# A change to a kernel

A Trainium2 kernel in raw Bass. Each change is traced through the code before it is run; then its result is given, and at the end why.

## The inputs

From the reference program:

~~~python
kernel_name = 'mk_adj_resnorm_d1_adj_r2_04b736'
_drawn_inputs = setup_inputs
def setup_inputs(seed: int=0):
    np.random.seed(seed)
    _w = jnp.asarray
    def _rec_inputs():
        import jax
        import jax.numpy as jnp
        _gk = jax.random.key(seed)
        x = 7.22e-05 + 1 * jax.random.normal(jax.random.fold_in(_gk, 1), (16, 512, 256), jnp.float32)
        _w = (1.0 + jnp.arange(512, dtype=jnp.float32)) ** (-0.5)
        _w = _w / _w.mean()
        _pij = jnp.clip(0.00390625 * _w[:, None] * _w[None, :], 0.0, 1.0)
        _a = jax.random.uniform(jax.random.fold_in(_gk, 2), (512, 512)) < _pij
        _a = jnp.logical_or(_a, jnp.swapaxes(_a, -1, -2))
        _a = jnp.logical_or(_a, jnp.eye(512, dtype=bool))
        _af = _a.astype(jnp.float32)
        _af = _af * jax.random.uniform(jax.random.fold_in(_gk, 3), (512, 512), jnp.float32, 0.05, 0.00390622)
        adj = _af
        return (x, adj)
    x, adj = _rec_inputs()
    def _L0_gnn_setup():
        import jax, jax.numpy as jnp
        import numpy as np
        B, N, D, T = (64, 128, 256, 3)
        def _lin(v, W, b):
            return jnp.einsum('...i,oi->...o', v, W) + b
        key = jax.random.key(seed)
        ks = jax.random.split(key, 12)
        s2 = 1.0 / np.sqrt(2 * D)
        s1 = 1.0 / np.sqrt(D)
        return {'x': jax.random.normal(ks[0], (B, N, D), jnp.float32), 'in_mat': jax.random.uniform(ks[1], (N, N), jnp.float32) / N, 'out_mat': jax.random.uniform(ks[2], (N, N), jnp.float32) / N, 'w3_w': jax.random.normal(ks[3], (D, 2 * D), jnp.float32) * s2, 'w3_b': jnp.zeros((D,), jnp.float32), 'u3_w': jax.random.normal(ks[4], (D, D), jnp.float32) * s1, 'u3_b': jnp.zeros((D,), jnp.float32), 'w4_w': jax.random.normal(ks[5], (D, 2 * D), jnp.float32) * s2, 'w4_b': jnp.zeros((D,), jnp.float32), 'w5_w': jax.random.normal(ks[6], (D, 2 * D), jnp.float32) * s2, 'w5_b': jnp.zeros((D,), jnp.float32), 'u5_w': jax.random.normal(ks[7], (D, D), jnp.float32) * s1, 'u5_b': jnp.zeros((D,), jnp.float32)}
    _L0_gnn_all = _L0_gnn_setup()
    _L0_gnn_in = {k: v for k, v in _L0_gnn_all.items() if k in ('w3_w', 'w3_b', 'u3_w', 'u3_b', 'w4_w', 'w4_b', 'w5_w', 'w5_b', 'u5_w', 'u5_b')}
    del _L0_gnn_all
    return {'x': x, 'adj': adj, 'L0_gnn_w3_w': _L0_gnn_in['w3_w'], 'L0_gnn_w3_b': _L0_gnn_in['w3_b'], 'L0_gnn_u3_w': _L0_gnn_in['u3_w'], 'L0_gnn_u3_b': _L0_gnn_in['u3_b'], 'L0_gnn_w4_w': _L0_gnn_in['w4_w'], 'L0_gnn_w4_b': _L0_gnn_in['w4_b'], 'L0_gnn_w5_w': _L0_gnn_in['w5_w'], 'L0_gnn_w5_b': _L0_gnn_in['w5_b'], 'L0_gnn_u5_w': _L0_gnn_in['u5_w'], 'L0_gnn_u5_b': _L0_gnn_in['u5_b']}
def setup_inputs(seed=0):
    import zlib
    import numpy as np
    out = dict(_drawn_inputs(seed))
    spreads = {'L0_gnn_w3_b': (0.0, 0.462),
     'L0_gnn_u3_b': (0.0, 0.409),
     'L0_gnn_w4_b': (0.0, 0.8),
     'L0_gnn_w5_b': (0.0, 0.1),
     'L0_gnn_u5_b': (0.0, 0.1)}
    factors = {'L0_gnn_w3_w': 3.969, 'L0_gnn_w4_w': 8.0}
    for name, (base, spread) in spreads.items():
        noise = np.random.default_rng([zlib.crc32(name.encode()), seed]).standard_normal(out[name].shape)
        drawn = base * np.exp(spread * noise) if base else spread * noise
        out[name] = jnp.asarray(drawn.astype(out[name].dtype))
    for name, factor in factors.items():
        out[name] = (out[name] * factor).astype(out[name].dtype)
    return out
~~~

## The kernel

This version passes the check below.

~~~python
from contextlib import ExitStack
import concourse.bass as bass
from concourse import mybir
def gated_graph_steps_kernel(nc: bass.Bass, x, adj, w3_w, w3_b, u3_w, u3_b, w4_w, w4_b,
                             w5_w, w5_b, u5_w, u5_b, out):
    F32 = mybir.dt.float32
    F32R = mybir.dt.float32r
    ALU = mybir.AluOpType
    ACT = mybir.ActivationFunctionType
    P = 128
    B, N, D = x.shape
    STEPS = 3
    SLOTS = 2
    PAIRS = B // SLOTS
    UNITS = STEPS * SLOTS
    NT = N // P
    DT = D // P
    HALVES = 2
    EPS = 1e-5
    WARM_UPS = 14
    LAST_STEP = UNITS - SLOTS
    NORMALISED_IN = (1, 2)
    QUAD = 32
    QUADS = P // QUAD
    MOVES = QUADS
    assert NT == QUADS and DT == HALVES and N == 512 and PAIRS >= 3
    def half(p, k, j):
        return 2 * UNITS * p + (2 * k + j + 1)
    def part(p, s, j):
        return 2 * SLOTS * p + (2 * s + j + 1)
    def once(p, s):
        return SLOTS * p + (s + 1)
    def summed(p, s, t):
        return SLOTS * NT * p + (NT * s + t + 1)
    def stored(p):
        return 16 * (p + 1)
    def moved(p, k):
        return 16 * MOVES * STEPS * p + 16 * MOVES * (k // SLOTS + 1)
    def x_moved(p):
        return 16 * MOVES * (p + 1)
    ctx = ExitStack()
    with ctx:
        def sb(name, shape, dt=F32):
            return ctx.enter_context(nc.sbuf_tensor(name, shape, dt))
        def sem(name):
            return ctx.enter_context(nc.semaphore(name))
        adjT_hi = sb("adjT_hi", [P, NT, N], F32R)
        adjT_lo = sb("adjT_lo", [P, NT, N], F32R)
        WEIGHTS = ("u3", "w4", "w3", "w5", "u5")
        wT_hi = {w: sb(f"{w}T_hi", [P, DT, D], F32R) for w in WEIGHTS}
        wT_lo = {w: sb(f"{w}T_lo", [P, DT, D], F32R) for w in WEIGHTS}
        BIASES = ("w3", "w4", "w5", "u3", "u5")
        bias_in = sb("bias_in", [P, len(BIASES), DT])
        bias = sb("bias", [P, 3, DT])
        ident = sb("ident", [P, P])
        minus_half = sb("minus_half", [P, NT])
        table_scratch = sb("table_scratch", [P, 1])
        x_in = [sb(f"x_in{s}", [P, NT, D]) for s in range(SLOTS)]
        x_mixed = [sb(f"x_mixed{s}", [P, NT, D]) for s in range(SLOTS)]
        x_res = [sb(f"x_res{s}", [P, NT, D]) for s in range(SLOTS)]
        x_blocks = [sb(f"x_blocks{s}", [P, NT * D]) for s in range(SLOTS)]
        h_blocks = [sb(f"h_blocks{s}", [P, NT * D]) for s in range(SLOTS)]
        nat = [sb(f"nat{s}", [P, NT * D]) for s in range(SLOTS)]
        nat_hi = [sb(f"nat_hi{s}", [P, NT * D], F32R) for s in range(SLOTS)]
        nat_lo = [sb(f"nat_lo{s}", [P, NT * D], F32R) for s in range(SLOTS)]
        hT = [sb(f"hT{s}", [P, DT, N]) for s in range(SLOTS)]
        hT_hi = [sb(f"hT_hi{s}", [P, DT, N], F32R) for s in range(SLOTS)]
        hT_lo = [sb(f"hT_lo{s}", [P, DT, N], F32R) for s in range(SLOTS)]
        y = [sb(f"y{s}", [P, NT, D]) for s in range(SLOTS)]
        stats = [sb(f"stats{s}", [P, NT, 6]) for s in range(SLOTS)]
        moments = [sb(f"moments{s}", [P, NT, 2]) for s in range(SLOTS)]
        var_eps = [sb(f"var_eps{s}", [P, NT]) for s in range(SLOTS)]
        rstd = [sb(f"rstd{s}", [P, NT]) for s in range(SLOTS)]
        last_stats = sb("last_stats", [P, NT, HALVES, 6])
        aT_hi = sb("aT_hi", [P, DT, N], F32R)
        aT_lo = sb("aT_lo", [P, DT, N], F32R)
        u_sb = sb("u_sb", [P, DT, N])
        r_sb = sb("r_sb", [P, DT, N])
        z_sb = sb("z_sb", [P, DT, N])
        v_sb = sb("v_sb", [P, DT, N])
        rh = sb("rh", [P, DT, N])
        rh_hi = sb("rh_hi", [P, DT, N], F32R)
        rh_lo = sb("rh_lo", [P, DT, N], F32R)
        change = sb("change", [P, DT, N])
        old_product = x_mixed[1][:, :, :].rearrange("p (d t) i -> p d (t i)", d=DT)
        adj_in = sb("adj_in", [P, NT, N])
        w_in = {"w3": v_sb, "w4": r_sb, "w5": z_sb,
                "u3": change[:, 0, :].rearrange("p (t d) -> p t d", t=DT),
                "u5": change[:, 1, :].rearrange("p (t d) -> p t d", t=DT)}
        w_sum = {"w4": rh[:, 0, :].rearrange("p (t d) -> p t d", t=DT),
                 "w3": rh[:, 1, :].rearrange("p (t d) -> p t d", t=DT),
                 "w5": u_sb[:, 0, :].rearrange("p (t d) -> p t d", t=DT)}
        w_nat = {**w_sum, "u3": w_in["u3"], "u5": w_in["u5"]}
        banks = [ctx.enter_context(nc.psum_tensor(f"bank{i}", [P, N], F32)) for i in range(8)]
        u_bank, ra_bank, z_bank, v_bank = banks[0:2], banks[2:4], banks[4:6], banks[6:8]
        PREP = [("adj", 0, 4), ("adj", 1, 5), ("adj", 2, 6), ("adj", 3, 7),
                ("u3", 0, 4), ("w4", 0, 5), ("w3", 0, 6), ("w5", 0, 7), ("u5", 0, 4)]
        SPLIT = {what: q + 1 for q, (what, i, bank) in enumerate(PREP)}
        x_loaded = [sem(f"x_loaded{s}") for s in range(SLOTS)]
        x_mixed_loaded = [sem(f"x_mixed_loaded{s}") for s in range(SLOTS)]
        x_kept = [sem(f"x_kept{s}") for s in range(SLOTS)]
        hT_moved = [sem(f"hT_moved{s}") for s in range(SLOTS)]
        nat_moved = [sem(f"nat_moved{s}") for s in range(SLOTS)]
        y_stored = [sem(f"y_stored{s}") for s in range(SLOTS)]
        adj_loaded = [sem(f"adj_loaded{j}") for j in range(HALVES)]
        w_loaded = {w: sem(f"{w}_loaded") for w in WEIGHTS}
        bias_loaded = sem("bias_loaded")
        prep_done = sem("prep_done")
        u_done = sem("u_done")
        r_done = sem("r_done")
        z_done = sem("z_done")
        v_done = sem("v_done")
        a_done = sem("a_done")
        last_transposed = sem("last_transposed")
        prep_hi = sem("prep_hi")
        u_copied = sem("u_copied")
        r_ready = sem("r_ready")
        z_ready = sem("z_ready")
        v_ready = sem("v_ready")
        rh_hi_ready = sem("rh_hi_ready")
        h_hi_ready = sem("h_hi_ready")
        nat_hi_ready = sem("nat_hi_ready")
        a_hi_ready = sem("a_hi_ready")
        w_added = sem("w_added")
        prep_lo = sem("prep_lo")
        bias_ready = sem("bias_ready")
        r_summed = sem("r_summed")
        z_summed = sem("z_summed")
        rh_ready = sem("rh_ready")
        rh_lo_ready = sem("rh_lo_ready")
        diff_ready = sem("diff_ready")
        change_ready = sem("change_ready")
        h_ready = sem("h_ready")
        h_blocks_ready = sem("h_blocks_ready")
        x_blocks_ready = sem("x_blocks_ready")
        h_lo_ready = sem("h_lo_ready")
        nat_lo_ready = sem("nat_lo_ready")
        a_lo_ready = sem("a_lo_ready")
        moments_ready = sem("moments_ready")
        var_ready = sem("var_ready")
        y_ready = sem("y_ready")
        new_part_ready = sem("new_part_ready")
        last_y_summed = sem("last_y_summed")
        last_y_ready = sem("last_y_ready")
        scratch_ready = sem("scratch_ready")
        ident_zero = sem("ident_zero")
        ident_ready = sem("ident_ready")
        exponent_ready = sem("exponent_ready")
        y_summed = sem("y_summed")
        old_product_ready = sem("old_product_ready")
        old_part_ready = sem("old_part_ready")
        rstd_ready = sem("rstd_ready")
        x_rows = x.rearrange("b (t p) d -> b p t d", p=P)
        x_mixed_rows = x.rearrange("b (p t) d -> b p t d", p=P)
        out_rows = out.rearrange("b (t p) d -> b p t d", p=P)
        HALF = NT * D // HALVES
        def flat_half(t, j):
            return t[:, j * HALF:(j + 1) * HALF]
        def by_quads(t, j):
            return t[:, :].rearrange("p (c a i) -> p a c i", a=QUADS, i=QUAD)[:, 2 * j:2 * j + 2]
        def nat_half(t, j):
            return t[:, :].rearrange("p (a c i) -> p a c i", a=QUADS, i=QUAD)[:, 2 * j:2 * j + 2]
        def residual_rows(s, t):
            h_rows = nat[s][:, :].rearrange("p (a t d i) -> p t d a i", a=QUADS, t=NT, d=DT)
            x_row, y_row = (n[s][:, t, :].rearrange("p (d a i) -> p d a i", d=DT, a=QUADS)
                            for n in (x_res, y))
            return y_row, h_rows[:, t], x_row
        def flat(t):
            return t[:, :, :].rearrange("p t d -> p (t d)")
        block = ctx.enter_context(nc.Block())
        @block.sync
        def _(sp):
            def move_h(p, k):
                s = k % SLOTS
                sp.wait_ge(h_blocks_ready, half(p, k, 1))
                for a in range(QUADS):
                    sp.dma_start(nat[s][:, a * D:(a + 1) * D],
                                 h_blocks[s][a * QUAD:(a + 1) * QUAD, :].rearrange("j (b x) -> j b x", b=QUADS)
                                 ).then_inc(nat_moved[s], 16)
            def move_x(p, s):
                sp.wait_ge(x_blocks_ready, part(p, s, 1))
                for q in range(QUADS):
                    sp.dma_start(hT[s][:, :, q * P:(q + 1) * P],
                                 x_blocks[s][q * QUAD:(q + 1) * QUAD, :].rearrange("i (a d n) -> i a d n",
                                                                                  a=QUADS, d=DT)
                                 ).then_inc(hT_moved[s], 16)
            adj_rows = adj.rearrange("(t p) m -> p t m", p=P)
            columns = N // HALVES
            sp.dma_start(adj_in[:, :, 0:columns], adj_rows[:, :, 0:columns]).then_inc(adj_loaded[0], 16)
            sp.dma_start(x_in[0][:, :, :], x_rows[0]).then_inc(x_loaded[0], 16)
            sp.dma_start(adj_in[:, :, columns:N], adj_rows[:, :, columns:N]).then_inc(adj_loaded[1], 16)
            sp.dma_start(x_mixed[0][:, :, :], x_mixed_rows[0]).then_inc(x_mixed_loaded[0], 16)
            for w, src in (("u3", u3_w), ("w4", w4_w)):
                sp.dma_start(w_in[w][:, :, :], src.rearrange("(t p) i -> p t i", p=P)).then_inc(w_loaded[w], 16)
            move_x(0, 0)
            sp.dma_start(x_in[1][:, :, :], x_rows[1]).then_inc(x_loaded[1], 16)
            sp.dma_start(x_mixed[1][:, :, :], x_mixed_rows[1]).then_inc(x_mixed_loaded[1], 16)
            move_x(0, 1)
            def store(p, s):
                sp.wait_ge(y_ready, once(p, s))
                sp.dma_start(out_rows[SLOTS * p + s], y[s][:, :, :]).then_inc(y_stored[s], 16)
            def pair(p, first, last):
                for k in range(UNITS - 1 if last else UNITS):
                    move_h(p, k)
                    if k == 0:
                        if not first:
                            sp.wait_ge(y_summed, summed(p - 1, 1, NT - 1))
                        for s in range(SLOTS):
                            sp.wait_ge(x_loaded[s], 16 * p + 16)
                            sp.dma_start(x_res[s][:, :, :], x_in[s][:, :, :]).then_inc(x_kept[s], 16)
                    if k >= LAST_STEP and not last:
                        move_x(p + 1, k % SLOTS)
                    if k < LAST_STEP and not last:
                        if k == 0:
                            sp.wait_ge(nat_lo_ready, half(p, 1, 1))
                            sp.wait_ge(x_blocks_ready, part(p, 1, 1))
                            for s in range(SLOTS):
                                sp.wait_ge(x_kept[s], 16 * p + 16)
                        s = k % SLOTS
                        row = SLOTS * p + (SLOTS + s)
                        if k < SLOTS:
                            sp.dma_start(x_mixed[s][:, :, :], x_mixed_rows[row]).then_inc(x_mixed_loaded[s], 16)
                        else:
                            sp.dma_start(x_in[s][:, :, :], x_rows[row]).then_inc(x_loaded[s], 16)
                    if k in NORMALISED_IN and not first:
                        store(p - 1, NORMALISED_IN.index(k))
            pair(0, True, False)
            with sp.Fori(1, PAIRS - 1) as p:
                pair(p, False, False)
            pair(PAIRS - 1, False, True)
            store(PAIRS - 1, 0)
            for i in range(HALVES):
                tiles = slice(i * NT // HALVES, (i + 1) * NT // HALVES)
                sp.wait_ge(last_y_ready, i + 1)
                sp.dma_start(out_rows[B - 1][:, tiles, :], y[1][:, tiles, :]).then_inc(y_stored[1], 16)
            sp.wait_ge(y_stored[0], stored(PAIRS))
            sp.wait_ge(y_stored[1], stored(PAIRS) + 16)
        @block.gpsimd
        def _(pool):
            nc.gpsimd.memset(table_scratch[:, :], 0.0).then_inc(scratch_ready, 1)
            for s in range(SLOTS):
                pool.sem_inc(y_stored[s], 16)
            nc.gpsimd.memset(ident[:, :], 0.0).then_inc(ident_zero, 1)
            pool.wait_ge(ident_zero, 1)
            nc.gpsimd.affine_select(out=ident[:, :], in_=ident[:, :], compare_op=ALU.not_equal, fill=1.0, base=0,
                                    pattern=[[-1, P]], channel_multiplier=1).then_inc(ident_ready, 1)
            pool.wait_ge(adj_loaded[1], 16)
            for w, src in (("w3", w3_w), ("w5", w5_w), ("u5", u5_w)):
                pool.dma_start(w_in[w][:, :, :], src.rearrange("(t p) i -> p t i", p=P)).then_inc(w_loaded[w], 16)
            for i, src in enumerate((w3_b, w4_b, w5_b, u3_b, u5_b)):
                pool.dma_start(bias_in[:, i, :], src.rearrange("(t p) -> p t", p=P),
                               allow_slow_non_contiguous=True).then_inc(bias_loaded, 16)
            nc.gpsimd.memset(minus_half[:, :], -0.5).then_inc(exponent_ready, 1)
            pool.wait_ge(exponent_ready, 1)
            def residual(p, s):
                pool.wait_ge(y_stored[s], stored(p))
                pool.wait_ge(x_kept[s], 16 * p + 16)
                pool.wait_ge(nat_moved[s], moved(p, LAST_STEP + s))
                for t in range(NT):
                    nc.gpsimd.tensor_tensor(*residual_rows(s, t), ALU.add).then_inc(y_summed, 1)
            def inverse_deviation(p, s):
                pool.wait_ge(var_ready, once(p, s))
                nc.gpsimd.tensor_tensor(rstd[s][:, :], var_eps[s][:, :], minus_half[:, :],
                                        ALU.pow).then_inc(rstd_ready, 1)
            with pool.Fori(0, PAIRS - 1) as p:
                for s in range(SLOTS):
                    inverse_deviation(p, s)
            p = PAIRS - 1
            residual(p, 0)
            for j in range(HALVES):
                pool.wait_ge(z_ready, half(p, UNITS - 1, j))
                nc.gpsimd.tensor_tensor(old_product[:, j, :], z_sb[:, j, :], hT[1][:, j, :],
                                        ALU.mult).then_inc(old_product_ready, 1)
                pool.wait_ge(old_product_ready, j + 1)
                nc.gpsimd.tensor_tensor(hT[1][:, j, :], hT[1][:, j, :], old_product[:, j, :],
                                        ALU.subtract).then_inc(old_part_ready, 1)
            for s in range(SLOTS):
                inverse_deviation(p, s)
        @block.tensor
        def _(pe):
            def product(bank, w_hi, w_lo, m_hi, m_lo, first, last):
                nc.tensor.matmul(bank[:, :], w_hi, m_hi, start=first, stop=False)
                nc.tensor.matmul(bank[:, :], w_hi, m_lo, start=False, stop=False)
                return nc.tensor.matmul(bank[:, :], w_lo, m_hi, start=False, stop=last)
            def weigh(bank, w, j, m_hi, m_lo, first=True, last=True):
                for d in range(DT):
                    cols = slice(j * P, (j + 1) * P)
                    done = product(bank, wT_hi[w][:, d, cols], wT_lo[w][:, d, cols], m_hi[:, d, :], m_lo[:, d, :],
                                   first and d == 0, last and d == DT - 1)
                return done
            def adjacency(p, k, j, first=False):
                s = k % SLOTS
                if not first:
                    pe.wait_ge(r_ready, half(p, k - 1, j))
                for t in range(NT):
                    if j == 0 and first and t % (NT // HALVES) == 0:
                        pe.wait_ge(nat_lo_ready, half(p, k, t // (NT // HALVES)))
                    elif j == 0 and t == 0:
                        pe.wait_ge(nat_lo_ready, half(p, k, 1))
                    if j == 0 and first:
                        pe.wait_ge(prep_lo, t + 1)
                    hi, lo = (n[s][:, t * D + j * P:t * D + (j + 1) * P] for n in (nat_hi, nat_lo))
                    done = product(ra_bank[j], hi, lo, adjT_hi[:, t, :], adjT_lo[:, t, :], t == 0, t == NT - 1)
                done.then_inc(a_done, 1)
            def prepare(q):
                what, i, bank = PREP[q]
                if what == "adj":
                    tiles = [adj_in[:, t, i * P:(i + 1) * P] for t in range(NT)]
                else:
                    tiles = [w_nat[what][:, t, d * P:(d + 1) * P] for d in range(DT) for t in range(DT)]
                for n, tile in enumerate(tiles):
                    done = nc.tensor.transpose(banks[bank][:, n * P:(n + 1) * P], tile, ident[:, :])
                done.then_inc(prep_done, 1)
            pe.wait_ge(ident_ready, 1)
            for _ in range(WARM_UPS):
                nc.tensor.transpose(v_bank[0][:, 0:P], ident[:, :], ident[:, :])
            for q in range(NT):
                pe.wait_ge(adj_loaded[q // (NT // HALVES)], 16)
                prepare(q)
            for j in range(HALVES):
                adjacency(0, 0, j, first=True)
            for q in range(NT, len(PREP)):
                w = PREP[q][0]
                if w in w_sum:
                    pe.wait_ge(w_added, 1 + list(w_sum).index(w))
                else:
                    pe.wait_ge(w_loaded[w], 16)
                if w == "u5":
                    pe.wait_ge(prep_lo, SPLIT["u3"])
                prepare(q)
            def pair(p, last):
                for k in range(UNITS):
                    s = k % SLOTS
                    pe.wait_ge(h_lo_ready, half(p, k, 1))
                    for j in range(HALVES):
                        weigh(u_bank[j], "u3", j, hT_hi[s], hT_lo[s]).then_inc(u_done, 1)
                    pe.wait_ge(a_lo_ready, half(p, k, 1))
                    if k == 0:
                        pe.wait_ge(prep_lo, len(PREP))
                    for j in range(HALVES):
                        weigh(ra_bank[j], "w4", j, aT_hi, aT_lo).then_inc(r_done, 1)
                    if k > 0:
                        pe.wait_ge(z_ready, half(p, k - 1, 1))
                    for j in range(HALVES):
                        weigh(z_bank[j], "w3", j, aT_hi, aT_lo).then_inc(z_done, 1)
                    if k > 0:
                        pe.wait_ge(v_ready, half(p, k - 1, 1))
                    for j in range(HALVES):
                        weigh(v_bank[j], "w5", j, aT_hi, aT_lo, last=False)
                    pe.wait_ge(rh_lo_ready, half(p, k, 1))
                    for j in range(HALVES):
                        weigh(v_bank[j], "u5", j, rh_hi, rh_lo, first=False).then_inc(v_done, 1)
                    if k < UNITS - 1 or not last:
                        for j in range(HALVES):
                            adjacency(p, k + 1, j)
                if last:
                    for j in range(HALVES):
                        pe.wait_ge(h_ready, half(p, UNITS - 1, j))
                        for t in range(NT):
                            done = nc.tensor.transpose(u_bank[j][:, t * P:(t + 1) * P],
                                                       hT[1][:, j, t * P:(t + 1) * P], ident[:, :])
                        done.then_inc(last_transposed, 1)
                else:
                    pe.wait_ge(z_ready, half(p, UNITS - 1, 1))
                    pe.wait_ge(v_ready, half(p, UNITS - 1, 1))
            with pe.Fori(0, PAIRS - 1) as p:
                pair(p, False)
            pair(PAIRS - 1, True)
        @block.scalar
        def _(act):
            def state_hi(p, k, s, j):
                nc.scalar.copy(hT_hi[s][:, j, :], hT[s][:, j, :]).then_inc(h_hi_ready, 1)
            def x_state_hi(p, s):
                act.wait_ge(hT_moved[s], x_moved(p))
                for j in range(HALVES):
                    state_hi(p, s, s, j)
            def new_rows(p, s):
                act.wait_ge(x_loaded[s], 16 * p + 16)
                for j in range(HALVES):
                    nc.scalar.copy(flat_half(nat_hi[s], j), flat_half(flat(x_in[s]), j)).then_inc(nat_hi_ready, 1)
            def a_high(p, k, j):
                act.wait_ge(a_done, half(p, k, j))
                nc.scalar.copy(aT_hi[:, j, :], ra_bank[j][:, :]).then_inc(a_hi_ready, 1)
            def load_table():
                nc.scalar.activation(table_scratch[:, :], table_scratch[:, :], ACT.Sigmoid)
            act.wait_ge(scratch_ready, 1)
            load_table()
            for q, (what, i, bank) in enumerate(PREP):
                if q == NT // HALVES:
                    new_rows(0, 0)
                if what == "u3":
                    a_high(0, 0, 0)
                    a_high(0, 0, 1)
                if what == "w4":
                    x_state_hi(0, 0)
                act.wait_ge(prep_done, q + 1)
                dst = adjT_hi[:, i, :] if what == "adj" else flat(wT_hi[what])
                nc.scalar.copy(dst, banks[bank][:, :]).then_inc(prep_hi, 1)
            act.wait_ge(prep_lo, len(PREP))
            def pair(p, last):
                def candidate(k):
                    for j in range(HALVES):
                        act.wait_ge(v_done, half(p, k, j))
                        nc.scalar.activation(v_sb[:, j, :], v_bank[j][:, :], ACT.Tanh,
                                             bias=bias[:, 2, j:j + 1]).then_inc(v_ready, 1)
                for k in range(UNITS):
                    s = k % SLOTS
                    for j in range(HALVES):
                        act.wait_ge(u_done, half(p, k, j))
                        nc.scalar.copy(u_sb[:, j, :], u_bank[j][:, :]).then_inc(u_copied, 1)
                    if 0 < k <= LAST_STEP:
                        for j in range(HALVES):
                            act.wait_ge(h_ready, half(p, k - 1, j))
                            state_hi(p, k + 1, 1 - s, j)
                    elif k == 0:
                        new_rows(p, 1)
                    elif not last:
                        new_rows(p + 1, 0)
                    for j in range(HALVES):
                        act.wait_ge(r_summed, half(p, k, j))
                        if k == 0 and j == 0:
                            act.wait_ge(bias_ready, 3)
                        nc.scalar.activation(r_sb[:, j, :], ra_bank[j][:, :], ACT.Sigmoid,
                                             bias=bias[:, 1, j:j + 1]).then_inc(r_ready, 1)
                    for j in range(HALVES):
                        act.wait_ge(rh_ready, half(p, k, j))
                        nc.scalar.copy(rh_hi[:, j, :], rh[:, j, :]).then_inc(rh_hi_ready, 1)
                    if 0 < k <= LAST_STEP:
                        act.wait_ge(nat_moved[1 - s], moved(p, k - 1))
                        for j in range(HALVES):
                            nc.scalar.copy(by_quads(nat_hi[1 - s], j),
                                           nat_half(nat[1 - s], j)).then_inc(nat_hi_ready, 1)
                    for j in range(HALVES):
                        act.wait_ge(z_summed, half(p, k, j))
                        nc.scalar.activation(z_sb[:, j, :], z_bank[j][:, :], ACT.Sigmoid,
                                             bias=bias[:, 0, j:j + 1]).then_inc(z_ready, 1)
                    if k == 0:
                        x_state_hi(p, 1)
                    if k == UNITS - 1 and not last:
                        x_state_hi(p + 1, 0)
                    candidate(k)
                    if k < UNITS - 1 or not last:
                        for j in range(HALVES):
                            a_high(p, k + 1, j)
            with act.Fori(0, PAIRS - 1) as p:
                load_table()
                pair(p, False)
            pair(PAIRS - 1, True)
        @block.vector
        def _(dve):
            def new_rows_low(p, s):
                for j in range(HALVES):
                    dve.wait_ge(nat_hi_ready, half(p, s, j))
                    nc.vector.tensor_tensor(flat_half(nat_lo[s], j), flat_half(flat(x_in[s]), j),
                                            flat_half(nat_hi[s], j), ALU.subtract).then_inc(nat_lo_ready, 1)
            def transpose_x(p, s):
                dve.wait_ge(x_mixed_loaded[s], 16 * p + 16)
                for d in range(DT):
                    nc.vector.transpose(
                        x_blocks[s][:, :].rearrange("p (a d r t) -> p d a t r", a=QUADS, d=DT, t=NT)[:, d],
                        x_mixed[s][:, :, :].rearrange("p t (d i a) -> p d a t i", d=DT, a=QUADS)[:, d],
                    ).then_inc(x_blocks_ready, 1)
            def state_low(p, k, s):
                for j in range(HALVES):
                    dve.wait_ge(h_hi_ready, half(p, k, j))
                    nc.vector.tensor_tensor(hT_lo[s][:, j, :], hT[s][:, j, :], hT_hi[s][:, j, :],
                                            ALU.subtract).then_inc(h_lo_ready, 1)
            def a_low(p, k, j):
                dve.wait_ge(a_hi_ready, half(p, k, j))
                nc.vector.tensor_tensor(aT_lo[:, j, :], ra_bank[j][:, :], aT_hi[:, j, :],
                                        ALU.subtract).then_inc(a_lo_ready, 1)
            def prepare_low(q):
                what, i, bank = PREP[q]
                hi, lo = (adjT_hi[:, i, :], adjT_lo[:, i, :]) if what == "adj" else \
                    (flat(wT_hi[what]), flat(wT_lo[what]))
                dve.wait_ge(prep_hi, q + 1)
                nc.vector.tensor_tensor(lo, banks[bank][:, :], hi, ALU.subtract).then_inc(prep_lo, 1)
            def add_weight_halves(w):
                dve.wait_ge(w_loaded[w], 16)
                nc.vector.tensor_tensor(w_sum[w], w_in[w][:, :, 0:D], w_in[w][:, :, D:2 * D],
                                        ALU.add).then_inc(w_added, 1)
            for q in range(NT):
                if q == NT // HALVES:
                    new_rows_low(0, 0)
                prepare_low(q)
            transpose_x(0, 0)
            add_weight_halves("w4")
            a_low(0, 0, 0)
            add_weight_halves("w3")
            add_weight_halves("w5")
            a_low(0, 0, 1)
            prepare_low(SPLIT["u3"] - 1)
            state_low(0, 0, 0)
            for q in range(SPLIT["u3"], len(PREP)):
                prepare_low(q)
            dve.wait_ge(bias_loaded, 16 * len(BIASES))
            for i, (a, b) in enumerate((("w3", "u3"), ("w4", "u3"), ("w5", "u5"))):
                nc.vector.tensor_tensor(bias[:, i, :], bias_in[:, BIASES.index(a), :],
                                        bias_in[:, BIASES.index(b), :], ALU.add).then_inc(bias_ready, 1)
            transpose_x(0, 1)
            def pair(p, first, last):
                def update(k, between=None, after=None):
                    s = k % SLOTS
                    def diff(j):
                        dve.wait_ge(v_ready, half(p, k, j))
                        nc.vector.tensor_tensor(change[:, j, :], v_sb[:, j, :], hT[s][:, j, :],
                                                ALU.subtract).then_inc(diff_ready, 1)
                    def gate(j):
                        dve.wait_ge(diff_ready, half(p, k, j))
                        dve.wait_ge(z_ready, half(p, k, j))
                        nc.vector.tensor_tensor(change[:, j, :], z_sb[:, j, :], change[:, j, :],
                                                ALU.mult).then_inc(change_ready, 1)
                    def add(j):
                        dve.wait_ge(change_ready, half(p, k, j))
                        nc.vector.tensor_tensor(hT[s][:, j, :], hT[s][:, j, :], change[:, j, :],
                                                ALU.add).then_inc(h_ready, 1)
                    def blocks(j):
                        dve.wait_ge(h_ready, half(p, k, j))
                        nc.vector.transpose(
                            h_blocks[s][:, :].rearrange("p (b t d i) -> p d b t i", b=QUADS, t=NT, d=DT)[:, j],
                            hT[s][:, j, :].rearrange("p (t j b) -> p b t j", t=NT, b=QUADS),
                        ).then_inc(h_blocks_ready, 1)
                    diff(0)
                    gate(0)
                    diff(1)
                    add(0)
                    gate(1)
                    add(1)
                    a_low(p, k + 1, 0)
                    blocks(0)
                    if between:
                        between[0](*between[1:])
                    a_low(p, k + 1, 1)
                    blocks(1)
                    if after:
                        after[0](*after[1:])
                def residual(p, s):
                    dve.wait_ge(y_stored[s], stored(p))
                    dve.wait_ge(x_kept[s], 16 * p + 16)
                    dve.wait_ge(nat_moved[s], moved(p, LAST_STEP + s))
                    for t in range(NT):
                        nc.vector.tensor_tensor(*residual_rows(s, t), ALU.add).then_inc(y_summed, 1)
                def last_unit():
                    k, s = UNITS - 1, 1
                    def new_part(j):
                        dve.wait_ge(v_ready, half(p, k, j))
                        nc.vector.tensor_tensor(change[:, j, :], z_sb[:, j, :], v_sb[:, j, :],
                                                ALU.mult).then_inc(new_part_ready, 1)
                    def add(j):
                        dve.wait_ge(old_part_ready, j + 1)
                        dve.wait_ge(new_part_ready, j + 1)
                        nc.vector.tensor_tensor(hT[s][:, j, :], hT[s][:, j, :], change[:, j, :],
                                                ALU.add).then_inc(h_ready, 1)
                    def half_residual(j):
                        dve.wait_ge(last_transposed, j + 1)
                        feats = slice(j * P, (j + 1) * P)
                        nc.vector.tensor_tensor(y[s][:, :, feats],
                                                u_bank[j][:, :].rearrange("p (t i) -> p t i", t=NT),
                                                x_res[s][:, :, feats], ALU.add).then_inc(last_y_summed, 1)
                    def half_statistics(j):
                        dve.wait_ge(last_y_summed, j + 1)
                        for t in range(NT):
                            nc.vector.bn_stats(last_stats[:, t, j, :], y[s][:, t, j * P:(j + 1) * P])
                    new_part(0)
                    add(0)
                    new_part(1)
                    dve.wait_ge(y_stored[s], stored(p))
                    dve.wait_ge(x_kept[s], 16 * p + 16)
                    half_residual(0)
                    add(1)
                    half_statistics(0)
                    half_residual(1)
                    half_statistics(1)
                    dve.drain()
                    for t in range(NT):
                        done = nc.vector.bn_aggr(moments[s][:, t, :],
                                                 last_stats[:, t, :, :].rearrange("p j n -> p (j n)"))
                    done.then_inc(moments_ready, 1)
                    variance(p, s)
                    normalise(p, 0)
                    normalise_last(p, s)
                def variance(p, s):
                    dve.wait_ge(moments_ready, once(p, s))
                    nc.vector.tensor_scalar(var_eps[s][:, :], moments[s][:, :, 1], EPS, None,
                                            ALU.add).then_inc(var_ready, 1)
                def statistics(p, s):
                    for t in range(NT):
                        dve.wait_ge(y_summed, summed(p, s, t))
                        nc.vector.bn_stats(stats[s][:, t, :], y[s][:, t, :])
                    dve.drain()
                    for t in range(NT):
                        done = nc.vector.bn_aggr(moments[s][:, t, :], stats[s][:, t, :])
                    done.then_inc(moments_ready, 1)
                    variance(p, s)
                def normalise(p, s):
                    dve.wait_ge(rstd_ready, once(p, s))
                    for t in range(NT):
                        done = nc.vector.tensor_scalar(y[s][:, t, :], y[s][:, t, :], moments[s][:, t, 0:1],
                                                       rstd[s][:, t:t + 1], ALU.subtract, ALU.mult)
                    done.then_inc(y_ready, 1)
                def normalise_last(p, s):
                    dve.wait_ge(rstd_ready, once(p, s))
                    for t in range(NT):
                        done = nc.vector.tensor_scalar(y[s][:, t, :], y[s][:, t, :], moments[s][:, t, 0:1],
                                                       rstd[s][:, t:t + 1], ALU.subtract, ALU.mult)
                        if t % (NT // HALVES) == NT // HALVES - 1:
                            done.then_inc(last_y_ready, 1)
                between, after = {}, {}
                if not last:
                    between[UNITS - 1], after[UNITS - 1] = (residual, p, 0), (statistics, p, 0)
                if not first:
                    between[0], after[0] = (residual, p - 1, 1), (statistics, p - 1, 1)
                    for s in range(SLOTS):
                        between[NORMALISED_IN[s]] = (normalise, p - 1, s)
                for k in range(UNITS):
                    s = k % SLOTS
                    for j in range(HALVES):
                        dve.wait_ge(r_done, half(p, k, j))
                        dve.wait_ge(u_copied, half(p, k, j))
                        nc.vector.tensor_tensor(ra_bank[j][:, :], ra_bank[j][:, :], u_sb[:, j, :],
                                                ALU.add).then_inc(r_summed, 1)
                    for j in range(HALVES):
                        dve.wait_ge(r_ready, half(p, k, j))
                        nc.vector.tensor_tensor(rh[:, j, :], r_sb[:, j, :], hT[s][:, j, :],
                                                ALU.mult).then_inc(rh_ready, 1)
                    for j in range(HALVES):
                        dve.wait_ge(rh_hi_ready, half(p, k, j))
                        nc.vector.tensor_tensor(rh_lo[:, j, :], rh[:, j, :], rh_hi[:, j, :],
                                                ALU.subtract).then_inc(rh_lo_ready, 1)
                    for j in range(HALVES):
                        dve.wait_ge(z_done, half(p, k, j))
                        nc.vector.tensor_tensor(z_bank[j][:, :], z_bank[j][:, :], u_sb[:, j, :],
                                                ALU.add).then_inc(z_summed, 1)
                    if 0 < k <= LAST_STEP:
                        for j in range(HALVES):
                            dve.wait_ge(nat_hi_ready, half(p, k + 1, j))
                            nc.vector.tensor_tensor(by_quads(nat_lo[1 - s], j), nat_half(nat[1 - s], j),
                                                    by_quads(nat_hi[1 - s], j),
                                                    ALU.subtract).then_inc(nat_lo_ready, 1)
                        state_low(p, k + 1, 1 - s)
                    if k == 0:
                        new_rows_low(p, 1)
                        state_low(p, 1, 1)
                    if k in (3, 4) and not last:
                        transpose_x(p + 1, k - 3)
                    if k == UNITS - 1 and not last:
                        new_rows_low(p + 1, 0)
                        state_low(p, UNITS, 0)
                    if last and k == UNITS - 1:
                        statistics(p, 0)
                        last_unit()
                    else:
                        update(k, between.get(k), after.get(k))
            pair(0, True, False)
            with dve.Fori(1, PAIRS - 1) as p:
                pair(p, False, False)
            pair(PAIRS - 1, False, True)
_INS = ['x', 'adj', 'L0_gnn_w3_w', 'L0_gnn_w3_b', 'L0_gnn_u3_w', 'L0_gnn_u3_b', 'L0_gnn_w4_w', 'L0_gnn_w4_b',
        'L0_gnn_w5_w', 'L0_gnn_w5_b', 'L0_gnn_u5_w', 'L0_gnn_u5_b']
_OUTS = [((16, 512, 256), 'float32')]
def kernel(**inputs):
    import numpy as _np
    import concourse.bacc as _bacc
    from concourse import mybir as _mybir
    from concourse.bass_utils import run_bass_kernel_spmd as _run
    nc = _bacc.Bacc("TRN2", target_bir_lowering=False, num_devices=1)
    arrays, args = {}, []
    for name in _INS:
        a = _np.ascontiguousarray(inputs[name])
        arrays[f"in_{name}_dram"] = a
        args.append(nc.dram_tensor(f"in_{name}_dram", a.shape, _mybir.dt.from_np(a.dtype), kind="ExternalInput").ap())
    for i, (shape, dtype) in enumerate(_OUTS):
        dt = _mybir.dt.from_np(_np.dtype(dtype))
        args.append(nc.dram_tensor(f"out_{i}_dram", shape, dt, kind="ExternalOutput").ap())
    gated_graph_steps_kernel(nc, *args)
    r = _run(nc, [arrays], core_ids=[0])
    return r.results[0]["out_0_dram"]
~~~

## The check

Each version is built for the chip and then run in the instruction-level simulator with its race detector on. The run must end, and the outputs must be finite and agree with the reference within bounds. A version can fail by a data race, a semaphore race, a deadlock, NaN or inf, wrong values, a read of memory that it has not written, or a refusal by the build. The simulator fills memory that was never written with NaN and refuses most reads of bytes that still belong to an earlier tile.

## Change 1, to the kernel above

~~~diff
--- before.py
+++ after.py
@@ -106,6 +106,7 @@
         w_loaded = {w: sem(f"{w}_loaded") for w in WEIGHTS}
         bias_loaded = sem("bias_loaded")
         prep_done = sem("prep_done")
+        x_transposed = sem("x_transposed")
         u_done = sem("u_done")
         r_done = sem("r_done")
         z_done = sem("z_done")
@@ -122,6 +123,7 @@
         nat_hi_ready = sem("nat_hi_ready")
         a_hi_ready = sem("a_hi_ready")
         w_added = sem("w_added")
+        first_hT_ready = sem("first_hT_ready")
         prep_lo = sem("prep_lo")
         bias_ready = sem("bias_ready")
         r_summed = sem("r_summed")
@@ -189,10 +191,8 @@
             sp.dma_start(adj_in[:, :, 0:columns], adj_rows[:, :, 0:columns]).then_inc(adj_loaded[0], 16)
             sp.dma_start(x_in[0][:, :, :], x_rows[0]).then_inc(x_loaded[0], 16)
             sp.dma_start(adj_in[:, :, columns:N], adj_rows[:, :, columns:N]).then_inc(adj_loaded[1], 16)
-            sp.dma_start(x_mixed[0][:, :, :], x_mixed_rows[0]).then_inc(x_mixed_loaded[0], 16)
             for w, src in (("u3", u3_w), ("w4", w4_w)):
                 sp.dma_start(w_in[w][:, :, :], src.rearrange("(t p) i -> p t i", p=P)).then_inc(w_loaded[w], 16)
-            move_x(0, 0)
             sp.dma_start(x_in[1][:, :, :], x_rows[1]).then_inc(x_loaded[1], 16)
             sp.dma_start(x_mixed[1][:, :, :], x_mixed_rows[1]).then_inc(x_mixed_loaded[1], 16)
             move_x(0, 1)
@@ -238,6 +238,9 @@
         @block.gpsimd
         def _(pool):
             nc.gpsimd.memset(table_scratch[:, :], 0.0).then_inc(scratch_ready, 1)
+            pool.sem_inc(x_mixed_loaded[0], 16)
+            pool.sem_inc(x_blocks_ready, HALVES)
+            pool.sem_inc(hT_moved[0], 16 * MOVES)
             for s in range(SLOTS):
                 pool.sem_inc(y_stored[s], 16)
             nc.gpsimd.memset(ident[:, :], 0.0).then_inc(ident_zero, 1)
@@ -315,6 +318,13 @@
             for _ in range(WARM_UPS):
                 nc.tensor.transpose(v_bank[0][:, 0:P], ident[:, :], ident[:, :])
             for q in range(NT):
+                if q == NT // HALVES:
+                    pe.wait_ge(x_loaded[0], 16)
+                    for j in range(HALVES):
+                        for t in range(NT):
+                            done = nc.tensor.transpose(u_bank[j][:, t * P:(t + 1) * P],
+                                                       x_in[0][:, t, j * P:(j + 1) * P], ident[:, :])
+                        done.then_inc(x_transposed, 1)
                 pe.wait_ge(adj_loaded[q // (NT // HALVES)], 16)
                 prepare(q)
             for j in range(HALVES):
@@ -325,9 +335,10 @@
                     pe.wait_ge(w_added, 1 + list(w_sum).index(w))
                 else:
                     pe.wait_ge(w_loaded[w], 16)
-                if w == "u5":
+                if w == PREP[-1][0]:
                     pe.wait_ge(prep_lo, SPLIT["u3"])
                 prepare(q)
+            pe.wait_ge(prep_lo, SPLIT["u3"])
             def pair(p, last):
                 for k in range(UNITS):
                     s = k % SLOTS
@@ -389,10 +400,11 @@
                 if q == NT // HALVES:
                     new_rows(0, 0)
                 if what == "u3":
+                    for j in range(HALVES):
+                        act.wait_ge(x_transposed, j + 1)
+                        nc.scalar.copy(hT_hi[0][:, j, :], u_bank[j][:, :]).then_inc(h_hi_ready, 1)
                     a_high(0, 0, 0)
                     a_high(0, 0, 1)
-                if what == "w4":
-                    x_state_hi(0, 0)
                 act.wait_ge(prep_done, q + 1)
                 dst = adjT_hi[:, i, :] if what == "adj" else flat(wT_hi[what])
                 nc.scalar.copy(dst, banks[bank][:, :]).then_inc(prep_hi, 1)
@@ -483,21 +495,26 @@
                 if q == NT // HALVES:
                     new_rows_low(0, 0)
                 prepare_low(q)
-            transpose_x(0, 0)
+            for j in range(HALVES):
+                dve.wait_ge(x_transposed, j + 1)
+                nc.vector.tensor_copy(hT[0][:, j, :], u_bank[j][:, :]).then_inc(first_hT_ready, 1)
+            for j in range(HALVES):
+                dve.wait_ge(h_hi_ready, half(0, 0, j))
+                nc.vector.tensor_tensor(hT_lo[0][:, j, :], u_bank[j][:, :], hT_hi[0][:, j, :],
+                                        ALU.subtract).then_inc(h_lo_ready, 1)
             add_weight_halves("w4")
             a_low(0, 0, 0)
             add_weight_halves("w3")
             add_weight_halves("w5")
             a_low(0, 0, 1)
-            prepare_low(SPLIT["u3"] - 1)
-            state_low(0, 0, 0)
-            for q in range(SPLIT["u3"], len(PREP)):
+            for q in range(NT, len(PREP)):
                 prepare_low(q)
             dve.wait_ge(bias_loaded, 16 * len(BIASES))
             for i, (a, b) in enumerate((("w3", "u3"), ("w4", "u3"), ("w5", "u5"))):
                 nc.vector.tensor_tensor(bias[:, i, :], bias_in[:, BIASES.index(a), :],
                                         bias_in[:, BIASES.index(b), :], ALU.add).then_inc(bias_ready, 1)
             transpose_x(0, 1)
+            dve.wait_ge(first_hT_ready, HALVES)
             def pair(p, first, last):
                 def update(k, between=None, after=None):
                     s = k % SLOTS
~~~

### Trace

1. The hunks in order.
- Two new semaphores: `x_transposed` and `first_hT_ready`.
- Sync: the load of `x_mixed[0]` and `move_x(0, 0)` are removed, with their increments of `x_mixed_loaded[0]` and `hT_moved[0]` and the wait on `x_blocks_ready`.
- GpSimd: `sem_inc` of `x_mixed_loaded[0]` by 16, `x_blocks_ready` by 2, `hT_moved[0]` by 64.
- TensorE: at q = 2, eight transposes of `x_in[0]` into `u_bank[0]` and `u_bank[1]` (banks 0 and 1), with `x_transposed` raised once per bank.
- TensorE: `w == "u5"` becomes `w == PREP[-1][0]`, and a second wait on `prep_lo` follows the loop.
- ScalarE: copies `u_bank[j]` into `hT_hi[0]` and drops `x_state_hi(0, 0)`.
- VectorE: copies `u_bank[j]` into `hT[0]`, forms `hT_lo[0]` from `u_bank[j]`, drops `transpose_x(0, 0)` and `state_low(0, 0, 0)`, and restarts the `prepare_low` loop at `NT`.
- VectorE: waits for `first_hT_ready` at 2 after `transpose_x(0, 1)`.

2. The TensorE transposes. Is the input landed, and are shape and layout right? `pe.wait_ge(x_loaded[0], 16)` covers the one load of `x_in[0]`, and `pe.wait_ge(ident_ready, 1)` stands earlier. `x_rows` is `b (t p) d -> b p t d`, so `x_in[0][:, t, j*P:(j+1)*P]` holds nodes t·128 to t·128+127 against features j·128 to j·128+127. Its transpose lands in columns t·128 to t·128+127 of bank j. For t = 0 to 3 that fills 512 fp32 columns, exactly 2 KiB. Partition is the feature and column is the node, which is how `weigh` contracts `m_hi[:, d, :]` and how `ra_bank` is laid out. Banks 0 and 1 have no earlier user: the warm-ups use bank 6 and `PREP` uses banks 4 to 7. The increment sits on the last transpose, and matmuls complete in program order on TensorE. `x_in[0]` is next overwritten at k = 2 of pair 0, behind `h_blocks_ready`, long after. Layout and ordering hold.

3. Who reads bank 0 once `x_transposed` reaches 1? Two engines wait on the same value.
- ScalarE: `act.wait_ge(x_transposed, j + 1)` then `nc.scalar.copy(hT_hi[0][:, j, :], u_bank[j][:, :])`.
- VectorE: `dve.wait_ge(x_transposed, j + 1)` then `nc.vector.tensor_copy(hT[0][:, j, :], u_bank[j][:, :])`.

Both read all 128 partitions of bank j, so all four quadrants. Does any wait put one read after the other?

4. Forward direction, ScalarE before VectorE. The ScalarE copy raises `h_hi_ready`. VectorE waits on `h_hi_ready` at `half(0, 0, j)`, 1 and 2, only in the second new loop, after both `tensor_copy` calls. Its last wait before the copies that involves ScalarE is `dve.wait_ge(prep_hi, 4)` in `prepare_low(3)`. ScalarE raises `prep_hi` to 4 at q = 3, and the new copies stand at q = 4, where `what == "u3"`. That wait therefore lies before the ScalarE reads and says nothing about them.

5. Reverse direction, VectorE before ScalarE. The `tensor_copy` raises `first_hT_ready`, and the only wait on it is `dve.wait_ge(first_hT_ready, HALVES)` on VectorE itself. Before its bank 0 copy ScalarE has waited on `scratch_ready`, `prep_done` up to 4, `x_loaded[0]` and `x_transposed`; these come from GpSimd, TensorE and a DMA. None passes through VectorE's new copies: TensorE's waits up to `prepare(3)` are on `ident_ready`, `x_loaded[0]` and `adj_loaded`. No edge exists in either direction.

6. How close do the two reads come? ScalarE finishes the `adjT_hi[:, 3, :]` copy, raises `prep_hi` to 4, and goes straight to bank 0, then bank 1. `x_transposed` is already 2, since the transposes precede `prepare(2)`. VectorE runs `prepare_low(3)` on bank 7, released by that same increment, then reads bank 0 and bank 1. The streams are offset by about one 512-column instruction, with nothing fixing the offset. The Trainium skill, "PSUM — Partial Sum Buffer", states that two engines touching one bank and quadrant at once raise a collision error, a ScalarE read against a VectorE read included, and that colliding readers mostly get wrong data. The other double reads in this kernel are chained: `a_low` waits on `a_hi_ready` before touching `ra_bank[j]`, and `prepare_low` waits on `prep_hi`. The new `tensor_copy` has no such wait, so banks 0 and 1 each have an unordered pair of readers on every schedule.

7. The `hT_lo[0]` subtraction. It waits on `h_hi_ready` at 1 and 2, so it follows the ScalarE read of the same bank and the write of `hT_hi[0]`. It takes one PSUM input, `u_bank[j]`, and one SBUF input, within VectorE's limit of one. ScalarE still raises `h_hi_ready` twice in the prologue and VectorE raises `h_lo_ready` twice, matching the removed `x_state_hi(0, 0)` and `state_low(0, 0, 0)`. This access is closed.

8. The first overwrite of banks 0 and 1. `weigh(u_bank[j], "u3", ...)` at p = 0, k = 0 stands behind `pe.wait_ge(h_lo_ready, half(0, 0, 1))`, value 2. That comes from the second subtraction, which follows both ScalarE copies by semaphore and both `tensor_copy` calls in VectorE's strict FIFO. Previously `h_lo_ready` also implied `prepare_low(4)`; the new `pe.wait_ge(prep_lo, SPLIT["u3"])`, value 5, covers `wT_lo["u3"]`. `PREP[-1][0]` is `"u5"`, so that condition is unchanged.

9. Is there a cycle? VectorE waits for `h_hi_ready`; ScalarE raises it before `a_high(0, 0, 0)` and needs only `x_transposed`. `adjacency(0, 0, 0, first=True)` needs `prep_lo` 1 to 4 and `nat_lo_ready` 1 and 2, all produced before VectorE's new loops. `range(NT, len(PREP))` runs q = 4 to 8, so `prep_lo` still ends at 9. Every wait can be met.

10. The seeded semaphores.
- `x_mixed_loaded[0]`: seed 16, next wait `transpose_x(1, 0)` at 32, needing the seed and the pair 0 load together. Pair 7 waits at 128, seed plus seven loads.
- `hT_moved[0]`: seed 64, `x_state_hi(1, 0)` waits `x_moved(1)` = 128.
- `x_blocks_ready`: seed 2, `move_x(0, 1)` waits `part(0, 1, 1)` = 4, needing the seed and both transposes of `transpose_x(0, 1)`.

Could a later increment stand in for a late seed? The seeds precede the `ident` memset on GpSimd, and `ident_ready` gates TensorE and through it the later producers. A partial count cannot reach these thresholds without the seed. `y_stored` is seeded by `pool.sem_inc` as well and is likewise a DMA semaphore. Counts agree.

11. `hT[0]` is first read by `rh` at k = 0, after `dve.wait_ge(first_hT_ready, HALVES)`, which closes the same-engine read after write. `x_mixed[0]`, `x_blocks[0]` are now first read in `transpose_x(1, 0)` and `move_x(1, 0)`, each after its write.

12. Weighing. Shapes, operands, counts and liveness hold. The one open finding is steps 3 to 6: ScalarE and VectorE read banks 0 and 1 with no ordering between them, in the prologue. The Trainium skill does not say whether a race detector counts read against read, which leaves some room for a pass, but it names the pair as a bank collision. The forecast is a PSUM bank conflict on `u_bank`, reported as a data race.

Verdict before the run: it fails with a data race (chance of passing: 17 in 100).

### Result

The version failed with a data race.

~~~text
PsumBankConflict: PSUM bank conflict (core 0): DVE READ(bank0) and the earlier Activation READ(bank0) both use PSUM bank 0, partitions 0-31, and nothing orders them: the earlier instruction is Activation instruction #8 and engine DVE is only synchronized with Activation instructions through #7.
Prior Instruction I-1587 : ACT TensorCopy wait:S[x_transposed]>=1 out=[dt.float32r@hT_hi0_set:[[1024, 128], [1, 512]]] in=[dt.float32@bank0_set:[[512, 128], [1, 512]]]  update:S[h_hi_ready]++1
Current Instruction I-2040 : DVE TensorCopy wait:S[x_transposed]>=1 out=[dt.float32@hT0_set:[[1024, 128], [1, 512]]] in=[dt.float32@bank0_set:[[512, 128], [1, 512]]]  update:S[first_hT_ready]++1
~~~

## Trying a fix

Steps 3 to 6 found this fault: Activation I-1587 and DVE I-2040 both wait only for `x_transposed` at 1 and both read bank 0. One read must wait for the other; `h_hi_ready`, which I-1587 raises, supplies that order, for bank 1 too.

~~~diff
--- before.py
+++ after.py
@@ -497,5 +497,5 @@
                 prepare_low(q)
             for j in range(HALVES):
-                dve.wait_ge(x_transposed, j + 1)
+                dve.wait_ge(h_hi_ready, half(0, 0, j))
                 nc.vector.tensor_copy(hT[0][:, j, :], u_bank[j][:, :]).then_inc(first_hT_ready, 1)
             for j in range(HALVES):
~~~

`half(0, 0, j)` is 1 and 2, so each `tensor_copy` follows the ScalarE copy of its own bank, and through that copy's wait on `x_transposed` also the transposes. ScalarE needs nothing from VectorE before these copies, so no cycle arises, and no count changes. The remaining risk is a fault that the conflict hid, likeliest in the seeded semaphores; their thresholds and order look sound, so a pass is expected. Chance of passing: 88 in 100.

The patched version passed the check.

The run confirms that waiting on `h_hi_ready` orders the two reads of each bank and that no other fault shows behind them; it was not run on a chip. This cures the fault. It makes ScalarE the first reader of each bank: VectorE may still copy bank 0 while ScalarE reads bank 1. The second loop's `h_hi_ready` waits are now redundant. ScalarE waiting on `first_hT_ready` would be another place to mend. The seeded counts were not tested alone.

## Why change 1 failed

The rule comes from the Trainium skill, "PSUM — Partial Sum Buffer": two engines on one bank and quadrant at once collide, read against read included, and colliding readers mostly get wrong data. A chip would be harmed whenever the reads overlap (not run). Before the change, both halves of the first state were formed from `hT[0]` in SBUF, so the prologue had no pair of readers on banks 0 and 1.

The trace in hindsight. The forecast was right, by the real cause. Steps 3 to 5 decided it, and they hold. The doubt in step 12, whether read against read is reported, is settled: the message names two READs. The pair on bank 1 from step 6 is not named in the message; the patched version orders it with `h_hi_ready` at 2. The seeded counts of step 10 stand unchanged in the patched version and raised nothing in the simulator. The timing offset in step 6 is an estimate, not run.

To carry over. When a change adds a second engine's access to one quadrant of a PSUM bank, even a read beside a read, a shared wait on the producer's semaphore is not enough: check that one access is ordered after the other's completion, directly or through a chain of waits, since the two collide when they overlap.
